# A change to a kernel

A Trainium2 kernel in raw Bass. Each change is traced through the code before it is run; then its result is given, and at the end why.

## The inputs

From the reference program:

~~~python
kernel_name = 'mk_audio_tower_d1_tok_audfeat768_r4_e4d5e6'
~~~

The reference program's inputs, by name, type and shape:

~~~text
x: float32 [128, 256, 192]
L0_tok_W_w: float32 [192, 192]
L0_tok_W_b: float32 [192]
L0_tok_b: float32 [192]
L0_tok_V_w: float32 [1, 192]
L0_tok_V_b: float32 [1]
L0_tok_P_w: float32 [192, 192]
L0_tok_P_b: float32 [192]
L0_attn_w_qkv: float32 [576, 192]
L0_attn_w_proj: float32 [192, 192]
L0_attn_b_proj: float32 [192]
L0_ffn_router_w: float32 [192, 4]
L0_ffn_router_b: float32 [4]
L0_ffn_w1: float32 [4, 192, 192]
L0_ffn_b1: float32 [4, 192]
L0_ffn_w2: float32 [4, 192, 192]
L0_ffn_b2: float32 [4, 192]
~~~

## The kernel

This version passes the check below. Parts that the changes do not touch are left out, as marked.

~~~python
import numpy as np
import concourse.bass as bass
from concourse import mybir
from contextlib import ExitStack
F32 = mybir.dt.float32
F16 = mybir.dt.float16
BF16 = mybir.dt.bfloat16
ALU = mybir.AluOpType
ACT = mybir.ActivationFunctionType
AX = mybir.AxisListType
C = 192
CA, CB = 128, 64
NT = 128
NP = 127
NS = 112
S = 256
HEADS, GRP, QUAD = 8, 2, 4
G8 = C // HEADS // 3
SCALE = float(C // HEADS) ** -0.5
EPS = 1e-5
NE = 4
HID = 192
HCH = NE * HID // 128
FAR = 2.0 ** 15
G = 4
SPLITS = (("wqkv", 512), ("wproj", C), ("wrouter", NE), ("w1", NE * HID))
def seen(count):
    return max(count, 0) if isinstance(count, int) else count
def within(x, n):
    return not isinstance(x, int) or 0 <= x < n
class Tensors:
    pass
def setup(nc, t, dram):
    with ExitStack() as ctx:
        sb = lambda name, shape, dt: ctx.enter_context(nc.sbuf_tensor(name, shape, dt))
        sem = lambda name: ctx.enter_context(nc.semaphore(name))
        splits = []
        for name, n in SPLITS:
            splits.append((name, [sb(f"{name}_{p}", [128, n], F32) for p in "abc"]))
        w2f = sb("w2f", [128, HCH, C], F32)
        b2f = sb("b2f", [128, C], F32)
        bprojf = sb("bprojf", [128, C], F32)
        wtf = [sb(f"wtf_{p}", [128, 2 * C], F32) for p in "ab"]
        btf, tokf = sb("btf", [128, 2 * C], F32), sb("tokf", [128, C], F32)
        loaded, zeroed, built, cleared, high = (sem(n) for n in ("weights_loaded", "zeroed", "matrices_built", "cleared", "high_made"))
        block = ctx.enter_context(nc.Block())
        loads = []
        for name, parts in splits:
            loads += [(w[:, :], dram[name][128 * k:128 * (k + 1), :]) for k, w in enumerate(parts)]
        loads += [(bprojf[:, :], dram["bproj"]), (b2f[:, :], dram["b2"]),
                  (wtf[0][:, :], dram["wt"][0:128, :]), (wtf[1][:, :], dram["wt"][128:256, :]), (btf[:, :], dram["bt"]), (tokf[:, :], dram["tok"]),
                  (t.vw[:, :], dram["vw"]), (t.vb[:, :], dram["vb"]),
                  (t.brouter[:, :], dram["brouter"]), (t.b1[:, :], dram["b1"]),
                  (w2f[:, :, :], dram["w2"].rearrange("(c p) d -> p c d", p=128))]
        @block.sync
        def _(sp):
            for dst, src in loads:
                sp.dma_start(dst, src).then_inc(loaded, 16)
            sp.wait_ge(loaded, 16 * len(loads))
        @block.gpsimd
        def _(pool):
            n = 0
            def diagonal(m, base, value=1.0):
                nonlocal n
                nc.gpsimd.memset(m[:, :], 0.0).then_inc(zeroed, 1)
                n += 1
                pool.wait_ge(zeroed, n)
                nc.gpsimd.affine_select(out=m[:, :], in_=m[:, :], compare_op=ALU.not_equal, fill=value, base=base,
                                        pattern=[[-1, 128]], channel_multiplier=1).then_inc(built, 1)
            diagonal(t.ident, 0)
            diagonal(t.below, -1)
            diagonal(t.above, 1)
            far = t.split["w1"][3][CB:128, :]
            pool.wait_ge(built, 3)
            nc.gpsimd.memset(far, FAR).then_inc(zeroed, 1)
            n += 1
            pool.wait_ge(zeroed, n)
            nc.gpsimd.affine_select(out=far, in_=far, compare_op=ALU.is_ge, fill=0.0, base=0,
                                    pattern=[[1, NE * HID]], channel_multiplier=-HID).then_inc(zeroed, 1)
            n += 1
            pool.wait_ge(zeroed, n)
            nc.gpsimd.affine_select(out=far, in_=far, compare_op=ALU.is_ge, fill=0.0, base=HID - 1,
                                    pattern=[[-1, NE * HID]], channel_multiplier=HID).then_inc(built, 1)
            pool.wait_ge(built, 4)
            nc.gpsimd.memset(t.half[:, :], -0.5)
            for e in range(NE):
                nc.gpsimd.memset(t.rank[:, :, e:e + 1], float(NE - e))
        @block.vector
        def _(dve):
            nc.vector.memset(t.bproj[:, :], 0.0).then_inc(cleared, 1)
            dve.wait_ge(loaded, 16 * len(loads))
            dve.wait_ge(cleared, 1)
            for name, (a, b, c) in splits:
                nc.vector.tensor_copy(t.split[name][0][:, :], a[:, :])
                nc.vector.tensor_copy(t.split[name][2][:, :], b[:, :])
                nc.vector.tensor_copy(t.third[name][:, :], c[:, :])
            nc.vector.tensor_copy(t.w2_hi[:, :, :], w2f[:, :, :])
            nc.vector.tensor_copy(t.b2[:, :], b2f[:, :])
            ahi, alo, both, low = t.wt
            nc.vector.tensor_copy(ahi[:, :], wtf[0][:, :])
            nc.vector.tensor_copy(both[0:CB, :], wtf[1][0:CB, :])
            nc.vector.tensor_copy(low[:, :], wtf[1][:, :])
            nc.vector.tensor_tensor(btf[CB:128, 0:C], btf[CB:128, 0:C], tokf[CB:128, :], ALU.add)
            nc.vector.tensor_copy(t.bproj[0:1, :], bprojf[0:1, :])
            nc.vector.tensor_copy(t.bproj[32:33, :], bprojf[32:33, :]).then_inc(high, 1)
            dve.wait_ge(high, 1)
            for name, (a, b, c) in splits:
                rows = CB if name == "w1" else 128
                nc.vector.tensor_tensor(t.split[name][1][:, :], a[:, :], t.split[name][0][:, :], ALU.subtract)
                nc.vector.tensor_tensor(t.split[name][3][0:rows, :], b[0:rows, :], t.split[name][2][0:rows, :], ALU.subtract)
            nc.vector.tensor_tensor(t.w2_lo[:, :, :], w2f[:, :, :], t.w2_hi[:, :, :], ALU.subtract)
            nc.vector.tensor_tensor(alo[:, :], wtf[0][:, :], ahi[:, :], ALU.subtract)
            nc.vector.tensor_tensor(both[CB:128, :], wtf[1][CB:128, :], low[CB:128, :], ALU.subtract).then_inc(high, 1)
            dve.wait_ge(high, 2)
            nc.vector.memset(low[CB:128, :], 0.0).then_inc(high, 1)
            dve.wait_ge(high, 3)
            nc.vector.tensor_copy(low[CB:CB + 1, :], btf[CB:CB + 1, :])
            nc.vector.tensor_copy(low[96:97, :], btf[96:97, :]).then_inc(high, 1)
            dve.wait_ge(high, 4)
            nc.vector.tensor_tensor(low[96:97, :], btf[96:97, :], low[96:97, :], ALU.subtract)
            nc.vector.tensor_tensor(t.b2[96:128, :], b2f[96:128, :], t.b2[96:128, :], ALU.subtract)
            nc.vector.tensor_tensor(t.bproj[32:33, :], bprojf[32:33, :], t.bproj[32:33, :], ALU.subtract)
def tokenize(nc, t, dram, NB):
    NG = NB // G
    with ExitStack() as ctx:
        sb = lambda name, shape, dt=F32: ctx.enter_context(nc.sbuf_tensor(name, shape, dt))
        ps = lambda name, shape, dt=F32: ctx.enter_context(nc.psum_tensor(name, shape, dt))
        sem = lambda name: ctx.enter_context(nc.semaphore(name))
        xt_a = sb("xt_a", [CA, 2, G, S])
        xt_b = sb("xt_b", [128, 2, G, S])
        xa_hi, xa_lo, xb_hi, xb_lo = (sb(n, [128, 2, G, S], F16) for n in ("xa_hi", "xa_lo", "xb_hi", "xb_lo"))
        zs = sb("zs", [128, 2, G, 2, C])
        tanhs = sb("tanhs", [128, 2, 2 * C])
        score = sb("score", [128, 2, G, 4])
        least = sb("least", [128, G])
        shifted = sb("shifted", [128, G, 4])
        expo = sb("expo", [128, G, 4])
        total = sb("total", [128, G])
        inv = sb("inv", [128, G])
        weight = sb("weight", [128, 2, G, 4])
# ... lines 141 to 158 left out
        act_split, pool_split = sem("act_split"), sem("pool_split")
        block = ctx.enter_context(nc.Block())
        def loop(eng, body):
            for i in range(-1, 3):
# ... lines 163 to 167 left out
            for i in range(3 + 2 * pairs, NG + 3):
                body(i, i % 2, i // 2)
        @block.sync
        def _(sp):
            xt_d = dram["xt"]
            def load_xt(g, par):
                if within(g, NG):
                    sp.wait_ge(pool_split, seen(g * 4 - 4))
                    for dst, lo, hi in ((xt_a[:, par], 0, CA), (xt_b[0:CB, par], CA, C), (xt_b[CB:128, par], CA, C)):
                        src = xt_d[bass.ds(g, 1), :, lo:hi, :].rearrange("g b c s -> c (g b) s")
                        sp.dma_start(dst, src).then_inc(xt_in[par], 16)
            def body(i, par, half):
                if isinstance(i, int) and i == -1:
                    load_xt(0, 0)
                load_xt(i + 2, par)
            loop(sp, body)
        @block.tensor
        def _(pe):
            pe.wait_ge(ones, 2)
            ahi, alo, both, low = t.wt
            def body(i, par, half):
                for k in range(G):
                    n, two = i * G + k, k % 2
                    if within(n, NB):
                        if k % 2 == 0:
                            pe.wait_ge(pool_split, seen(i * 4 + 2 + 2 * (k // 2)))
                        pe.wait_ge(act_z, seen(n - 1))
                        for odd in range(2):
                            o, cols = pa[two][:, odd, 0:2 * C], slice(odd * 128, (odd + 1) * 128)
                            nc.tensor.matmul(o, xa_hi[:, par, k, cols], ahi[:, :], start=True, stop=False)
                            nc.tensor.matmul(o, xa_hi[:, par, k, cols], alo[:, :], start=False, stop=False)
                            nc.tensor.matmul(o, xa_lo[:, par, k, cols], ahi[:, :], start=False, stop=False)
                            nc.tensor.matmul(o, xb_hi[:, par, k, cols], both[:, :], start=False, stop=False)
                            last = nc.tensor.matmul(o, xb_lo[:, par, k, cols], low[:, :], start=False, stop=True)
                        last.then_inc(pe_a, 1)
                    if k == 0 and within(i - 1, NG):
                        pe.wait_ge(dve_score, seen(i * G))
                        nc.tensor.matmul(p_down, t.below[:, :], score[:, 1 - par, :, 0:2],
                                         start=True, stop=True).then_inc(pe_down, 1)
                    if k == 2 and within(i - 1, NG):
                        pe.wait_ge(dve_weight, seen(i))
                        nc.tensor.matmul(p_up, t.above[:, :], weight[:, 1 - par, :, 2:4],
                                         start=True, stop=True).then_inc(pe_up, 1)
                    u = n - 2 * G
                    if within(u, NB):
                        pe.wait_ge(dve_band, seen(u + 1))
                        pe.wait_ge(act_h, seen(u - 1))
                        for odd in range(2):
                            last = nc.tensor.matmul(ph[two][:, 0:C], band[:, two, odd, :], zs[:, par, k, odd, :],
                                                    start=(odd == 0), stop=(odd == 1))
                        last.then_inc(pe_h, 1)
            loop(pe, body)
        @block.scalar
        def _(act):
            def split(i, par, half, k):
                if within(i + 1, NG):
                    two = slice(k // 2 * 2, k // 2 * 2 + 2)
                    if k == 0:
                        act.wait_ge(xt_in[1 - par], seen((half + par) * 48 + 48))
                        act.wait_ge(pe_a, seen(i * G))
                    if k % 2 == 0:
                        nc.scalar.activation(xa_hi[:, 1 - par, two, :], xt_a[:, 1 - par, two, :], ACT.Copy).then_inc(act_split, 1)
                    else:
                        nc.scalar.activation(xb_hi[:, 1 - par, two, :], xt_b[:, 1 - par, two, :], ACT.Copy).then_inc(act_split, 1)
            def body(i, par, half):
                for k in range(G):
                    n, two = i * G + k, k % 2
                    if within(n, NB):
                        act.wait_ge(pe_a, seen(n + 1))
                        act.wait_ge(dve_score, seen(n - 1))
                        nc.scalar.activation(tanhs[:, two, :].rearrange("p (o c) -> p o c", o=2), pa[two][:, :, 0:C], ACT.Tanh).then_inc(act_tanh, 1)
                        act.wait_ge(pe_h, seen(n - 2 * G + 1))
                        nc.scalar.activation(zs[:, par, k, :, :], pa[two][:, :, C:2 * C], ACT.Copy).then_inc(act_z, 1)
                    split(i, par, half, k)
                    if k == 1 and within(i - 1, NG):
                        act.wait_ge(dve_shifted, seen(i))
                        nc.scalar.activation(expo[:, :, :], shifted[:, :, :], ACT.Exp).then_inc(act_exp, 1)
                    u = n - 2 * G - 1
                    if within(u, NB):
                        act.wait_ge(pe_h, seen(u + 1))
                        nc.scalar.activation(t.h[:, bass.ds(u * C, C)], ph[1 - two][:, 0:C], ACT.Copy).then_inc(act_h, 1)
            loop(act, body)
        @block.vector
        def _(dve):
            nc.vector.tensor_copy(vw, t.vw[:, :])
            nc.vector.tensor_copy(below, t.below[:, :])
            nc.vector.memset(xb_lo[CB:128, :, :, :], 1.0).then_inc(ones, 1)
            nc.vector.memset(expo[:, :, :], 0.0).then_inc(ones, 1)
            dve.wait_ge(ones, 2)
            def softmax(i, par, step):
                g = i - 1
                if not within(g, NG):
                    return
                if step == 0:
                    dve.wait_ge(pe_down, seen(i))
                    nc.vector.tensor_copy(score[:, par, :, 2:4], p_down.rearrange("p (b l) -> p b l", l=2))\
                        .then_inc(dve_right, 1)
                    dve.wait_ge(dve_right, seen(2 * i - 1))
                    nc.vector.tensor_reduce(least[:, :], score[:, par, :, :], AX.X, ALU.max, negate=True).then_inc(dve_right, 1)
                    dve.wait_ge(dve_right, seen(2 * i))
                    nc.vector.tensor_tensor(shifted[:, :, :], score[:, par, :, :],
                                            least[:, :].unsqueeze(2).broadcast_to([128, G, 4]), ALU.add).then_inc(dve_shifted, 1)
                elif step == 1:
                    dve.wait_ge(act_exp, seen(i))
                    nc.vector.tensor_reduce(total[:, :], expo[:, :, :], AX.X, ALU.add).then_inc(dve_total, 1)
                    dve.wait_ge(dve_total, seen(2 * i - 1))
                    nc.vector.reciprocal(inv[:, :], total[:, :]).then_inc(dve_total, 1)
                    dve.wait_ge(dve_total, seen(2 * i))
                    nc.vector.tensor_tensor(weight[:, par, :, :], expo[:, :, :],
                                            inv[:, :].unsqueeze(2).broadcast_to([128, G, 4]), ALU.mult).then_inc(dve_weight, 1)
                elif step == 2:
                    dve.wait_ge(pe_up, seen(i))
                    nc.vector.tensor_copy(weight_up[:, par, :, :], p_up.rearrange("p (b l) -> p b l", l=2))\
                        .then_inc(dve_up, 1)
            def body(i, par, half):
                for k in range(G):
                    n, two = i * G + k, k % 2
                    u = n - 2 * G + 1
                    if within(u, NB):
                        up, kk = (par, k + 1) if k < G - 1 else (1 - par, 0)
                        dve.wait_ge(pool_diag, seen(u + 1))
                        dve.wait_ge(pe_h, seen(u - 1))
                        if k == G - 1:
                            dve.wait_ge(dve_up, seen(i))
                        for odd in range(2):
                            last = nc.vector.scalar_tensor_tensor(out=band[:, 1 - two, odd, :], in0=below,
                                                                  scalar=weight_up[:, up, kk, odd:odd + 1],
                                                                  in1=diag[:, 1 - two, odd, :], op0=ALU.mult, op1=ALU.add)
                        last.then_inc(dve_band, 1)
                    if within(n, NB):
                        dve.wait_ge(act_tanh, seen(n + 1))
                        for odd in range(2):
                            last = nc.vector.tensor_tensor_reduce(out=tanhs[:, two, odd * C:(odd + 1) * C], in0=tanhs[:, two, odd * C:(odd + 1) * C],
                                                                  in1=vw, scale=1.0, scalar=t.vb[:, 0:1], op0=ALU.mult,
                                                                  op1=ALU.add, accum_out=score[:, par, k, odd:odd + 1])
                        last.then_inc(dve_score, 1)
                    softmax(i, 1 - par, k)
                    u = n - 2 * G - 1
                    if within(u, NB):
                        dve.wait_ge(act_h, seen(u + 1))
                        nc.vector.bn_stats(t.stats[:, bass.ds(u * 6, 6)], t.h[:, bass.ds(u * C, C)]).then_inc(dve_stats, 1)
            loop(dve, body)
        @block.gpsimd
        def _(pool):
            def body(i, par, half):
                for k in range(G):
                    n, two = i * G + k, k % 2
                    u = n - 2 * G + 1
                    if within(u, NB):
                        up, kk = (par, k + 1) if k < G - 1 else (1 - par, 0)
                        if k == G - 1:
                            pool.wait_ge(dve_weight, seen(i))
                        pool.wait_ge(dve_band, seen(u - 1))
                        if k % 2 == 0 and within(i + 1 - (k == 0), NG):
                            pool.wait_ge(pool_split, seen(i * 4 + 4 + k))
                        nc.gpsimd.tensor_tensor(diag[:, 1 - two, :, :], t.ident[:, :].unsqueeze(1).broadcast_to([128, 2, 128]),
                                                weight[:, up, kk, 0:2].unsqueeze(2).broadcast_to([128, 2, 128]), ALU.mult)\
                            .then_inc(pool_diag, 1)
                    if within(i + 1, NG):
                        both = slice(k // 2 * 2, k // 2 * 2 + 2)
                        pool.wait_ge(act_split, seen(i * 4 + 5 + k))
                        if k % 2 == 0:
                            pool.wait_ge(pool_split, seen(i * 4 + 4 + k))
                            nc.gpsimd.tensor_tensor(xa_lo[:, 1 - par, both, :], xt_a[:, 1 - par, both, :], xa_hi[:, 1 - par, both, :], ALU.subtract)\
                                .then_inc(pool_split, 1)
                        else:
                            if within(u, NB):
                                pool.wait_ge(pool_diag, seen(u + 1))
                            nc.gpsimd.tensor_tensor(xb_lo[0:CB, 1 - par, both, :], xt_b[0:CB, 1 - par, both, :], xb_hi[0:CB, 1 - par, both, :],
                                                    ALU.subtract).then_inc(pool_split, 1)
            loop(pool, body)
def norm_terms(nc, t, NB, name):
    with ExitStack() as ctx:
        sb = lambda n, shape: ctx.enter_context(nc.sbuf_tensor(name + n, shape, F32))
        step, var_made, root_made = (ctx.enter_context(nc.semaphore(name + n)) for n in ("step", "var_made", "root_made"))
        mean, gap, sq, var = (sb(x, [128, NB]) for x in ("mean", "gap", "sq", "var"))
        st = t.stats[:, 0:6 * NB].rearrange("p (b s) -> p b s", s=6)
        block = ctx.enter_context(nc.Block())
        @block.vector
        def _(dve):
            nc.vector.tensor_tensor(mean[:, :], st[:, :, 1], st[:, :, 4], ALU.add)
            nc.vector.tensor_tensor(gap[:, :], st[:, :, 1], st[:, :, 4], ALU.subtract)
            nc.vector.tensor_tensor(var[:, :], st[:, :, 2], st[:, :, 5], ALU.add).then_inc(step, 1)
            dve.wait_ge(step, 1)
            nc.vector.tensor_tensor(sq[:, :], gap[:, :], gap[:, :], ALU.mult)
            nc.vector.tensor_scalar(var[:, :], var[:, :], 1.0 / C, EPS, ALU.mult, ALU.add).then_inc(step, 1)
            dve.wait_ge(step, 2)
            nc.vector.scalar_tensor_tensor(out=var[:, :], in0=sq[:, :], scalar=0.25, in1=var[:, :],
                                           op0=ALU.mult, op1=ALU.add).then_inc(var_made, 1)
            dve.wait_ge(root_made, 1)
            nc.vector.scalar_tensor_tensor(out=t.shift[:, 0:NB], in0=mean[:, :], scalar=-0.5, in1=t.rstd[:, 0:NB],
                                           op0=ALU.mult, op1=ALU.mult)
        @block.gpsimd
        def _(pool):
            pool.wait_ge(var_made, 1)
            nc.gpsimd.tensor_tensor(t.rstd[:, 0:NB], var[:, :], t.half[:, 0:NB], ALU.pow).then_inc(root_made, 1)
def attend(nc, t, NB):
    with ExitStack() as ctx:
        sb = lambda name, shape, dt=F32: ctx.enter_context(nc.sbuf_tensor(name, shape, dt))
        ps = lambda name, shape, dt=F32: ctx.enter_context(nc.psum_tensor(name, shape, dt))
        sem = lambda name: ctx.enter_context(nc.semaphore(name))
        U = 4
        NQ, NK = 3 * HEADS, 3 * HEADS
        K0 = NQ * 32
        scaled, moved = sb("scaled", [128, C]), sb("moved", [128, 1])
        hn = sb("hn", [128, C])
        hx = sb("hx", [128, 2, 2 * C], F16)
        ay = sb("ay", [128, 2 * C], F16)
        att = sb("att", [128, C])
        xt = sb("xt", [128, 3, 128], F16)
        yt = sb("yt", [128, 3, 128], F16)
        raw = sb("raw", [128, 5 * HEADS, G8])
        qk = sb("qk", [128, 2, K0 + NK * 32], F16)
        vn = sb("vn", [128, U, 3 * HEADS * 32])
        kt = sb("kt", [128, U, 3, GRP, 128], F16)
        qt = sb("qt", [128, 2, 2, GRP, 128], F16)
        qm = sb("qm", [128, 2, 3, GRP, 128], F16)
        top = sb("tops", [128, 2, QUAD, 10])
        probs = sb("probs", [128, 2, HEADS, 768])
        ot = sb("ot", [128, 3, 128])
        inv = sb("att_inv", [128, 3, HEADS])
        one = sb("one", [128, 1])
        ones16 = sb("ones16", [128, 128], F16)
        p_ma = ps("p_maxa", [128, 8, 128])
        p_mb = ps("p_maxb", [128, 4, 128])
        p_s = [ps("p_s0", [128, 4, 128]), ps("p_s1", [128, 4, 128])]
        p_s5 = ps("p_s5", [128, 4, 128])
        p_o = ps("p_o", [128, 4, 128])
        p_z = ps("p_z", [128, 512])
        def slots(ring, first, n):
            return qk[:, ring, first:first + n * 32].rearrange("p (s d) -> p s d", d=32)
        consts, zeros, sp_ready = sem("consts"), sem("zeros"), sem("sp_ready")
        pool_scaled, pool_xhi, pool_x = sem("pool_scaled"), sem("pool_xhi"), sem("pool_x")
        pool_yhi, pool_y = sem("pool_yhi"), sem("pool_y")
        pool_khigh, pool_k, pool_qhigh, pool_q, pool_q5 = (sem(n) for n in ("pool_khigh", "pool_k", "pool_qhigh", "pool_q", "pool_q5"))
        dma_x, dma_k, dma_q, dma_y, dma_qm = (sem(n) for n in ("dma_x", "dma_k", "dma_q", "dma_y", "dma_qm"))
        pe_qkv, act_qk, act_v = sem("pe_qkv"), sem("act_qk"), sem("act_v")
        pe_fc = [sem(f"pe_fc{u}") for u in range(4)]
        pe_ma = [sem(f"pe_ma{u}") for u in range(4)]
        pe_mb = [sem(f"pe_mb{u}") for u in range(4)]
        dve_ma = [sem(f"dve_ma{u}") for u in range(4)]
        dve_mb = [sem(f"dve_mb{u}") for u in range(4)]
        dve_min = sem("dve_min")
        pe_half = [sem(f"pe_half{u}") for u in range(4)]
        pe_s1 = [sem(f"pe_s1{u}") for u in range(4)]
        pe_s0 = [sem(f"pe_s0{u}") for u in range(4)]
        act_e5, act_e1, act_e0 = ([sem(f"act_e{n}{u}") for u in range(4)] for n in (5, 1, 0))
        pe_pv = sem("pe_pv")
        act_ot, pe_on, dve_inv, dve_att = sem("act_ot"), sem("pe_on"), sem("dve_inv"), sem("dve_att")
        pe_proj, dve_h = sem("pe_proj"), sem("dve_h")
        block = ctx.enter_context(nc.Block())
        def loop(eng, body):
            for i in range(-4, 3):
# ... lines 421 to 425 left out
            for i in range(3 + U * rounds, NB + 3):
                body(i, i % U)
        @block.sync
        def _(sp):
            def ready(signal, count):
                sp.wait_ge(signal, count)
                sp.sem_inc(sp_ready, 1)
            def body(i, r):
                if within(i + 3, NB):
                    ready(pool_x, seen(i + 4))
                    if within(i + 2, NB):
                        ready(pe_qkv, seen(i + 3))
                    sp.dma_start_transpose(xt[:, :, :], hx[:, (r + 1) % 2, :]).then_inc(dma_x, 16)
                if within(i + 2, NB):
                    ready(pool_k, seen(i + 3))
                    if within(i - 2, NB):
                        ready(pe_s0[3], seen(i - 1))
                    sp.dma_start_transpose(kt[:, (r + 2) % U].rearrange("p k g n -> p (k g) n"), qk[:, r % 2, K0:K0 + 768]).then_inc(dma_k, 16)
                    ready(pool_q, seen(i + 3))
                    if within(i, NB):
                        ready(pe_ma[1], seen(i + 1))
                        ready(pe_mb[1], seen(i + 1))
                    sp.dma_start_transpose(qt[:, r % 2].rearrange("p k g n -> p (k g) n"), qk[:, r % 2, 0:512]).then_inc(dma_q, 16)
                if within(i - 2, NB):
                    ready(pool_y, seen(i - 1))
                    if within(i - 3, NB):
                        ready(pe_proj, seen(i - 2))
                    sp.dma_start_transpose(yt[:, :, :], ay[:, :]).then_inc(dma_y, 16)
                if within(i + 1, NB):
                    ready(dve_min, seen(i + 2))
                    ready(pool_q5, seen(i + 2))
                    if within(i - 1, NB):
                        ready(pe_s0[3], seen(i))
                    sp.dma_start_transpose(qm[:, (r + 1) % 2].rearrange("p v g n -> p (v g) n"), qk[:, (r + 1) % 2, 0:768]).then_inc(dma_qm, 16)
            loop(sp, body)
        def z_reader(i, use):
            while not isinstance(i, int) or i >= -4:
                i, use = (i, 0) if use else (i - 1, 1)
                if use == 0 and within(i + 3, NB):
                    return act_v, i + 4
                if use == 1 and within(i - 2, NB):
                    return dve_h, i - 1
            return consts, 0
        @block.tensor
        def _(pe):
            pe.wait_ge(consts, 3)
# ... lines 472 to 479 left out
                def score(o, j, kind, versions):
                    return nc.tensor.matmul(o, kt[full(j), r, kind, g, :], qm[full(j), r % 2, versions, g, :],
                                            start=True, stop=True, skip_group_check=True)
                def maximum(o, j, kind, cols):
                    return nc.tensor.matmul(o, qt[short(j), rq, kind, gm, :], kt[short(j), rk, cols, gm, :],
                                            start=True, stop=True, skip_group_check=True)
# ... lines 486 to 527 left out
            def qkv(i):
                if within(i + 3, NB):
                    pe.wait_ge(dma_x, seen(16 * (i + 4)))
                    pe.wait_ge(*z_reader(i, 0))
                    rows(p_z[:, :], xt, "wqkv").then_inc(pe_qkv, 1)
            def proj(i):
                if within(i - 2, NB):
                    pe.wait_ge(dma_y, seen(16 * (i - 1)))
                    pe.wait_ge(*z_reader(i, 1))
                    rows(p_z[:, 0:C], yt, "wproj", t.bproj).then_inc(pe_proj, 1)
# ... lines 538 to 553 left out
            def outputs_t(i):
                if within(i - 1, NB):
                    pe.wait_ge(act_ot, seen(i))
                    for x in range(3):
                        last = nc.tensor.transpose(p_o[:, x, :], ot[:, x, :], t.ident[:, :])
                    last.then_inc(pe_on, 1)
# ... lines 560 to 574 left out
            loop(pe, body)
        @block.scalar
        def _(act):
            def exponentials(i, r, u):
                if within(i, NB):
                    h = 2 * u
                    act.wait_ge(pe_s1[u], seen(i + 1))
                    nc.scalar.activation(probs[:, r % 2, h + 1, 0:512], p_s[1][:, :, :].rearrange("p x n -> p (x n)"), ACT.Exp,
                                         scale=SCALE).then_inc(act_e1[u], 1)
                    act.wait_ge(pe_half[u], seen(2 * i + 2))
                    nc.scalar.activation(probs[:, r % 2, h:h + 2, 512:768],
                                         p_s5[:, :, :].rearrange("p (h x) n -> p h (x n)", h=2), ACT.Exp, scale=SCALE).then_inc(act_e5[u], 1)
                    act.wait_ge(pe_s0[u], seen(i + 1))
                    nc.scalar.activation(probs[:, r % 2, h, 0:512], p_s[0][:, :, :].rearrange("p x n -> p (x n)"), ACT.Exp,
                                         scale=SCALE).then_inc(act_e0[u], 1)
            def body(i, r):
                exponentials(i, r, 0)
                exponentials(i, r, 1)
                if within(i - 1, NB):
                    act.wait_ge(pe_pv, seen(i))
                    nc.scalar.activation(ot[:, :, :], p_o[:, 0:3, :], ACT.Copy).then_inc(act_ot, 1)
                exponentials(i, r, 2)
                if within(i + 3, NB):
                    act.wait_ge(pe_qkv, seen(i + 4))
                    if within(i + 2, NB):
                        act.wait_ge(pool_q, seen(i + 3))
                    nc.scalar.activation(raw[:, :, :].rearrange("p s d -> p (s d)"), p_z[:, 0:320], ACT.Copy).then_inc(act_qk, 1)
                    nc.scalar.activation(vn[:, (r + 3) % U, :].rearrange("p (s d) -> p s d", d=32)[:, :, 0:G8],
                                         p_z[:, 320:512].rearrange("p (s d) -> p s d", d=G8), ACT.Copy).then_inc(act_v, 1)
                exponentials(i, r, 3)
            loop(act, body)
        @block.vector
        def _(dve):
            nc.vector.memset(qk[:, :, :].rearrange("p m n -> p (m n)"), 0.0)
            nc.vector.memset(vn[:, :, :].rearrange("p m n -> p (m n)"), 0.0).then_inc(zeros, 1)
            nc.vector.memset(ones16[:, :], 1.0).then_inc(consts, 1)
            dve.wait_ge(zeros, 1)
            for ring in range(2):
                last = nc.vector.memset(slots(ring, K0, NK)[:, :, 24:25], 1.0)
            last.then_inc(consts, 1)
            nc.vector.memset(vn[:, :, :].rearrange("p m (s d) -> p (m s) d", d=32)[:, :, G8:G8 + 1], 1.0).then_inc(consts, 1)
            def maxima(i, r, u):
                bm, pair = (i + 1, 2 + (1 - u)) if u < 2 else (i + 2, 1 - (u - 2))
                q = (r + 1) % 2 if u < 2 else r % 2
                if within(bm, NB):
                    dve.wait_ge(pe_ma[u], seen(bm + 1))
                    nc.vector.tensor_reduce(top[:, q, pair, 4:10], p_ma[:, 0:6, 0:NP], AX.X, ALU.max, negate=True).then_inc(dve_ma[u], 1)
                    dve.wait_ge(pe_mb[u], seen(bm + 1))
                    nc.vector.tensor_reduce(top[:, q, pair, 0:4], p_mb[:, :, 0:NP], AX.X, ALU.max, negate=True).then_inc(dve_mb[u], 1)
            def body(i, r):
                maxima(i, r, 0)
                if within(i - 3, NB):
                    dve.wait_ge(dve_h, seen(i - 2))
                    nc.vector.bn_stats(t.stats[:, bass.ds((i - 3) * 6, 6)], t.h[:, bass.ds((i - 3) * C, C)])
                maxima(i, r, 1)
                if within(i + 1, NB):
                    dve.wait_ge(dve_mb[1], seen(i + 2))
                    got = top[:, (r + 1) % 2]
                    four = got[:, :, 0:8].rearrange("p a (e k) -> p a e k", e=2)
                    fifth = got[:, :, 8:10]
                    low = [slots((r + 1) % 2, 256 * x, HEADS)[:, :, 24].rearrange("p (a e) -> p a e", e=2) for x in range(3)]
                    nc.vector.tensor_tensor(low[0], four[:, :, :, 0], four[:, :, :, 1], ALU.min)
                    nc.vector.tensor_tensor(low[1], four[:, :, :, 2], fifth, ALU.min)
                    nc.vector.tensor_tensor(low[2], four[:, :, :, 3], fifth, ALU.min).then_inc(dve_min, 1)
                maxima(i, r, 2)
                if within(i - 1, NB):
                    dve.wait_ge(pe_on, seen(i))
                    on = p_o[:, 0:3, :].rearrange("p x (h d) -> p x h d", d=16)
                    nc.vector.reciprocal(inv[:, :, :], on[:, :, :, G8]).then_inc(dve_inv, 1)
                    dve.wait_ge(dve_inv, seen(i))
                    dve.wait_ge(pool_y, seen(i - 1))
                    nc.vector.tensor_tensor(att[:, :].rearrange("p (x h d) -> p x h d", x=3, d=G8), on[:, :, :, 0:G8],
                                            inv[:, :, :].unsqueeze(3).broadcast_to([128, 3, HEADS, G8]), ALU.mult).then_inc(dve_att, 1)
                maxima(i, r, 3)
                if within(i - 2, NB):
                    b = i - 2
                    dve.wait_ge(pe_proj, seen(b + 1))
                    nc.vector.tensor_tensor(t.h[:, bass.ds(b * C, C)], p_z[:, 0:C], t.h[:, bass.ds(b * C, C)], ALU.add).then_inc(dve_h, 1)
            loop(dve, body)
        @block.gpsimd
        def _(pool):
            nc.gpsimd.memset(one[:, :], 1.0)
            def halves(i, r):
                ring, both = (r + 1) % 2, 2 * HEADS
                q, k = slots(ring, 0, NQ), slots(ring, K0, NK)
                twice = lambda v, n: v.unsqueeze(2).broadcast_to([128, n, 2, G8])
                times = lambda n: one[:, :].unsqueeze(2).unsqueeze(3).broadcast_to([128, n, 2, G8])
                pool.wait_ge(act_qk, seen(i + 4))
                if within(i + 1, NB):
                    pool.wait_ge(dma_k, seen(16 * (i + 2)))
                nc.gpsimd.tensor_tensor(k[:, :, 0:16].rearrange("p s (z d) -> p s z d", z=2), twice(raw[:, both:, :], NK), times(NK), ALU.mult)\
                    .then_inc(pool_khigh, 1)
                pool.wait_ge(pool_khigh, seen(i + 4))
                nc.gpsimd.tensor_tensor(k[:, :, 16:24], raw[:, both:, :], k[:, :, 0:8], ALU.subtract).then_inc(pool_k, 1)
                if within(i + 1, NB):
                    pool.wait_ge(dma_qm, seen(16 * (i + 2)))
                nc.gpsimd.tensor_tensor(q[:, 0:both, :].rearrange("p s (z d) -> p s z d", z=2)[:, :, :, 0:G8],
                                        twice(raw[:, 0:both, :], both), times(both), ALU.mult).then_inc(pool_qhigh, 1)
                pool.wait_ge(pool_qhigh, seen(i + 4))
                nc.gpsimd.tensor_tensor(q[:, 0:both, 8:16], raw[:, 0:both, :], q[:, 0:both, 0:8], ALU.subtract).then_inc(pool_q, 1)
                pool.wait_ge(pool_q, seen(i + 4))
                nc.gpsimd.tensor_tensor(q[:, both:NQ, 0:24], q[:, HEADS:both, 0:24],
                                        one[:, :].unsqueeze(2).broadcast_to([128, HEADS, 24]), ALU.mult).then_inc(pool_q5, 1)
            def body(i, r):
                if within(i + 4, NB):
                    b = i + 4
                    nc.gpsimd.tensor_tensor(scaled[:, :], t.h[:, bass.ds(b * C, C)], t.rstd[:, bass.ds(b, 1)].broadcast_to([128, C]), ALU.mult)
                    nc.gpsimd.tensor_copy(moved[:, :], t.shift[:, bass.ds(b, 1)]).then_inc(pool_scaled, 1)
                    pool.wait_ge(pool_scaled, seen(b + 1))
                    nc.gpsimd.tensor_tensor(hn[:, :], scaled[:, :], moved[:, :].broadcast_to([128, C]), ALU.add)
                    if within(i + 2, NB):
                        pool.wait_ge(dma_x, seen(16 * (i + 3)))
                    nc.gpsimd.tensor_tensor(hx[:, r % 2, 0:C], scaled[:, :], moved[:, :].broadcast_to([128, C]), ALU.add).then_inc(pool_xhi, 1)
                    pool.wait_ge(pool_xhi, seen(b + 1))
                    nc.gpsimd.tensor_tensor(hx[:, r % 2, C:2 * C], hn[:, :], hx[:, r % 2, 0:C], ALU.subtract).then_inc(pool_x, 1)
                if within(i + 3, NB):
                    halves(i, r)
                if within(i - 1, NB):
                    pool.wait_ge(dve_att, seen(i))
                    if within(i - 2, NB):
                        pool.wait_ge(dma_y, seen(16 * (i - 1)))
                    nc.gpsimd.tensor_tensor(ay[:, 0:C], att[:, :], one[:, :].broadcast_to([128, C]), ALU.mult).then_inc(pool_yhi, 1)
                    pool.wait_ge(pool_yhi, seen(i))
                    nc.gpsimd.tensor_tensor(ay[:, C:2 * C], att[:, :], ay[:, 0:C], ALU.subtract).then_inc(pool_y, 1)
            loop(pool, body)
def feed_forward(nc, t, dram, NB):
    NG = NB // G
    NW = G * NT
    U = 4
    with ExitStack() as ctx:
        sb = lambda name, shape, dt=F32: ctx.enter_context(nc.sbuf_tensor(name, shape, dt))
        ps = lambda name, shape, dt=F32: ctx.enter_context(nc.psum_tensor(name, shape, dt))
        sem = lambda name: ctx.enter_context(nc.semaphore(name))
# ... lines 708 to 721 left out
        one = sb("f_one", [128, 1])
# ... lines 723 to 736 left out
        stored = [sem("stored_even"), sem("stored_odd")]
        block = ctx.enter_context(nc.Block())
        def loop(eng, body):
            for i in range(-2, 3):
# ... lines 741 to 745 left out
            for i in range(3 + U * rounds, NG + 1):
                body(i, i % U, (i - 1) // 2)
        @block.sync
        def _(sp):
            def ready(signal, count):
                sp.wait_ge(signal, count)
                sp.sem_inc(sp_ready, 1)
            def body(i, r, half):
                if within(i - 1, NG):
                    ready(dve_y, seen(i * G))
                    for lo, hi in ((0, NS), (NS, NP)):
                        dst = dram["out"][bass.ds(i - 1, 1), :, lo:hi, :].rearrange("g b p d -> p (g b) d")
                        sp.dma_start(dst, out_sb[lo:hi, (r - 1) % 2, :, :]).then_inc(stored[(r - 1) % 2], 16)
                if within(i + 1, NG):
                    ready(dve_pick, seen(i + 2))
                    ready(pool_x, seen((i + 2) * G))
                    if within(i - 1, NG):
                        ready(pe_w[HCH - 1], seen(i))
                        ready(pe_w2[0], seen(i))
                    sp.dma_start_transpose(pkt[:, (r + 1) % 2], pk[:, (r + 1) % U].rearrange("p g n -> p (g n)")).then_inc(dma_pk, 16)
                if within(i + 2, NG):
                    ready(pool_x, seen((i + 3) * G))
                    if within(i - 2, NG):
                        ready(pe_w[HCH - 1], seen(i - 1))
                    sp.dma_start_transpose(xt[:, (r + 2) % U].rearrange("p g k n -> p (g k) n"),
                                           hx[:, r % 2].rearrange("p g n -> p (g n)")).then_inc(dma_x, 16)
            loop(sp, body)
            for par in range(2):
                sp.wait_ge(stored[par], 32 * ((NG + 1 - par) // 2))
        @block.tensor
        def _(pe):
            (wa, wal, wb, wbl), wc = t.split["w1"], t.third["w1"]
# ... lines 778 to 807 left out
            def down(g, ring, c):
                if within(g, NG):
# ... lines 810 to 820 left out
                    if c < HCH - 1:
                        last.then_inc(pe_w2[c], 1)
            def body(i, r, half):
                for c in range(HCH):
                    up(i, r, c)
# ... lines 826 to 831 left out
            loop(pe, body)
        @block.scalar
        def _(act):
            def norm(i, k):
                n = (i + 2) * G + k
                if within(i + 2, NG):
                    act.wait_ge(pool_x, seen(n - 1))
                    nc.scalar.activation(hn[:, k % 2, :], t.h[:, bass.ds(n * C, C)], ACT.Identity,
                                         scale=t.rstd[:, bass.ds(n, 1)], bias=t.shift[:, bass.ds(n, 1)]).then_inc(act_ln, 1)
            def body(i, r, half):
                for c in range(HCH):
                    if c < G:
                        norm(i, c)
                    if within(i, NG):
                        act.wait_ge(pe_w[c], seen(i + 1))
                        if c >= 2:
                            act.wait_ge(dve_lo[c - 2], seen(i + 1))
                        else:
                            act.wait_ge(dve_lo[c + HCH - 2], seen(i))
                        nc.scalar.activation(gel[:, c % 2, :], p_w[c % 3][:, :], ACT.Gelu, bias=t.b1[:, c:c + 1]).then_inc(act_g[c], 1)
                        act.wait_ge(act_g[c], seen(i + 1))
                        if c >= 3:
                            act.wait_ge(pe_w2[c - 3], seen(i + 1))
                        elif c < 2:
                            act.wait_ge(pe_w2[c + 3], seen(i))
                        else:
                            act.wait_ge(pe_y, seen(i * G))
                        nc.scalar.activation(ghi[:, c % 3, :], gel[:, c % 2, :], ACT.Copy).then_inc(act_hi[c], 1)
            loop(act, body)
        @block.vector
        def _(dve):
            nc.vector.memset(pk[:, :, :, :].rearrange("p r g n -> p (r g n)"), 0.0).then_inc(consts, 1)
            def low(i, c):
                if within(i, NG):
                    dve.wait_ge(act_hi[c], seen(i + 1))
                    nc.vector.tensor_tensor(glo[:, c % 3, :], gel[:, c % 2, :], ghi[:, c % 3, :], ALU.subtract).then_inc(dve_lo[c], 1)
            def choose(i, r):
                g1 = i + 2
                if not within(i + 1, NG):
                    return
                spread = lambda v: v.unsqueeze(2).broadcast_to([128, G, NE])
                dve.wait_ge(pe_log, seen(g1))
                nc.vector.tensor_tensor(logit[:, :, :], p_log[:, :, :], t.brouter[:, :, :], ALU.add).then_inc(steps[0], 1)
                dve.wait_ge(steps[0], seen(g1))
                nc.vector.tensor_reduce(top[:, :], logit[:, :, :], AX.X, ALU.max).then_inc(steps[1], 1)
                dve.wait_ge(steps[1], seen(g1))
                nc.vector.tensor_tensor(ranked[:, :, :], logit[:, :, :], spread(top[:, :]), ALU.is_equal).then_inc(steps[2], 1)
                dve.wait_ge(steps[2], seen(g1))
                nc.vector.tensor_tensor(ranked[:, :, :], ranked[:, :, :], t.rank[:, :, :], ALU.mult).then_inc(steps[3], 1)
                dve.wait_ge(steps[3], seen(g1))
                nc.vector.tensor_reduce(best[:, :], ranked[:, :, :], AX.X, ALU.max).then_inc(steps[4], 1)
                dve.wait_ge(steps[4], seen(g1))
                if within(i - 3, NG):
                    dve.wait_ge(dma_pk, seen(16 * (i - 2)))
                both = pk[:, (r + 1) % U, :, 68:124].rearrange("p g (z e) -> p g z e", z=2)[:, :, :, 0:NE]
                nc.vector.tensor_tensor(both, ranked[:, :, :].unsqueeze(2).broadcast_to([128, G, 2, NE]),
                                        best[:, :].unsqueeze(2).unsqueeze(3).broadcast_to([128, G, 2, NE]), ALU.is_equal)\
                    .then_inc(steps[5], 1)
                dve.wait_ge(steps[5], seen(g1))
                nc.vector.tensor_scalar(pk[:, (r + 1) % U, :, 64:68], pk[:, (r + 1) % U, :, 68:72], -1.0, FAR, ALU.add, ALU.mult)\
                    .then_inc(dve_pick, 1)
            def output(i, r, half, k):
                if within(i - 1, NG):
                    n = (i - 1) * G + k
                    dve.wait_ge(pe_y, seen(n + 1))
                    dve.wait_ge(pool_x, seen(n + 1))
                    if k == 0:
                        dve.wait_ge(stored[(r - 1) % 2], seen(half * 32))
                    nc.vector.tensor_tensor(out_sb[:, (r - 1) % 2, k, :], p_y[k][:, 0:C], res[:, (r - 1) % U, k, :], ALU.add)\
                        .then_inc(dve_y, 1)
            def body(i, r, half):
                low(i, 0)
                choose(i, r)
                low(i, 1)
                for k in range(G):
                    output(i, r, half, k)
                for c in range(2, HCH):
                    low(i, c)
            loop(dve, body)
        @block.gpsimd
        def _(pool):
            nc.gpsimd.memset(one[:, :], 1.0).then_inc(consts, 1)
            pool.wait_ge(consts, 2)
            def body(i, r, half):
                if not within(i + 2, NG):
                    return
                for k in range(G):
                    n = (i + 2) * G + k
                    ring = (r + 2) % U
                    x = hx[:, r % 2, k, :]
                    pool.wait_ge(act_ln, seen(n + 1))
                    if k == 0 and within(i, NG):
                        pool.wait_ge(dma_x, seen(16 * (i + 1)))
                    if k == 0 and within(i - 2, NG):
                        pool.wait_ge(dma_pk, seen(16 * (i - 1)))
                        pool.wait_ge(dve_y, seen((i - 1) * G))
                    nc.gpsimd.tensor_tensor(x[:, 0:C], hn[:, k % 2, :], one[:, :].broadcast_to([128, C]), ALU.mult).then_inc(pool_hi, 1)
                    nc.gpsimd.tensor_tensor(res[:, ring, k, :], t.h[:, bass.ds(n * C, C)], hn[:, k % 2, :], ALU.add)
                    nc.gpsimd.tensor_tensor(pk[:, ring, k, 0:CB], hn[:, k % 2, CA:C], one[:, :].broadcast_to([128, CB]), ALU.mult)
                    pool.wait_ge(pool_hi, seen(n + 1))
                    nc.gpsimd.tensor_tensor(x[:, C:2 * C], hn[:, k % 2, :], x[:, 0:C], ALU.subtract).then_inc(pool_x, 1)
            loop(pool, body)
def audio_tower(nc, dram, NB):
    t = Tensors()
    with ExitStack() as ctx:
        sb = lambda name, shape, dt=F32: ctx.enter_context(nc.sbuf_tensor(name, shape, dt))
        t.h = sb("h", [128, NB * C])
        t.stats = sb("stats", [128, NB * 6])
        t.rstd = sb("rstd", [128, NB])
        t.shift = sb("shift", [128, NB])
        t.half = sb("half", [128, NB])
        t.ident = sb("ident", [128, 128])
        t.rank = sb("rank", [128, G, NE])
        t.vb = sb("vb", [128, 1])
        t.bproj = sb("bproj", [128, C], F16)
        t.brouter = sb("brouter", [128, G, NE])
        t.b1 = sb("b1", [128, HCH])
        t.w2_hi, t.w2_lo = (sb(n, [128, HCH, C], F16) for n in ("w2_hi", "w2_lo"))
        t.b2 = sb("b2", [128, C], F16)
        t.split = {name: [sb(f"{name}_{p}", [128, n], F16) for p in ("ahi", "alo", "bhi", "blo")] for name, n in SPLITS}
        t.third = {name: sb(name + "_chi", [128, n], F16) for name, n in SPLITS}
        with ExitStack() as first:
            own = lambda name, shape: first.enter_context(nc.sbuf_tensor(name, shape, F32))
            t.below, t.above = own("below", [128, 128]), own("above", [128, 128])
            half = lambda name, shape: first.enter_context(nc.sbuf_tensor(name, shape, F16))
            t.wt = [half("wt_" + n, [128, 2 * C]) for n in ("ahi", "alo", "both", "low")]
            t.vw = own("vw", [128, C])
            setup(nc, t, dram)
            tokenize(nc, t, dram, NB)
        norm_terms(nc, t, NB, "first_")
        attend(nc, t, NB)
        norm_terms(nc, t, NB, "second_")
        feed_forward(nc, t, dram, NB)
def kernel(x, L0_tok_W_w, L0_tok_W_b, L0_tok_b, L0_tok_V_w, L0_tok_V_b, L0_tok_P_w, L0_tok_P_b,
           L0_attn_w_qkv, L0_attn_w_proj, L0_attn_b_proj, L0_ffn_router_w, L0_ffn_router_b,
           L0_ffn_w1, L0_ffn_b1, L0_ffn_w2, L0_ffn_b2):
    import concourse.bacc as bacc
    from concourse.bass_utils import run_bass_kernel_spmd
    x = np.asarray(x)
    NB = x.shape[0]
    arr = {}
    arr["xt"] = x.reshape(NB // G, G, 128, 2, C).transpose(0, 1, 4, 3, 2).reshape(NB // G, G, C, S)
    wt = np.concatenate([np.asarray(L0_tok_W_w).T, np.asarray(L0_tok_P_w).T], axis=1)
    arr["wt"] = np.concatenate([wt, wt[CA:]])
    arr["bt"] = np.broadcast_to(np.concatenate([np.asarray(L0_tok_W_b), np.asarray(L0_tok_P_b)]), (128, 2 * C))
    arr["tok"] = np.broadcast_to(np.asarray(L0_tok_b), (128, C))
    arr["vw"] = np.broadcast_to(np.asarray(L0_tok_V_w).reshape(1, C), (128, C))
    arr["vb"] = np.broadcast_to(np.asarray(L0_tok_V_b).reshape(1, 1), (128, 1))
    w = np.asarray(L0_attn_w_qkv).reshape(3, HEADS, 3, G8, C).transpose(4, 0, 2, 1, 3).reshape(C, 3 * C)
    v = w[:, 2 * C:].reshape(C, 3, GRP, QUAD, G8).transpose(0, 1, 3, 2, 4).reshape(C, C)
    arr["wqkv"] = np.concatenate([w[:, C // 3:2 * C], v], axis=1)
    arr["wproj"] = np.asarray(L0_attn_w_proj).T.reshape(3, GRP, QUAD, G8, C).transpose(0, 2, 1, 3, 4).reshape(C, C)
    arr["bproj"] = np.broadcast_to(np.asarray(L0_attn_b_proj).reshape(1, C), (128, C))
    arr["wrouter"] = np.asarray(L0_ffn_router_w)
    arr["brouter"] = np.broadcast_to(np.asarray(L0_ffn_router_b).reshape(1, 1, NE), (128, G, NE))
    arr["w1"] = np.asarray(L0_ffn_w1).transpose(1, 0, 2).reshape(C, NE * HID)
    arr["b1"] = np.asarray(L0_ffn_b1).reshape(HCH, 128).T
    arr["w2"] = np.asarray(L0_ffn_w2).reshape(NE * HID, C)
    b2 = np.asarray(L0_ffn_b2)
    arr["b2"] = np.zeros((128, C), b2.dtype)
    arr["b2"][68:68 + NE] = b2
    arr["b2"][96:96 + NE] = b2
    for name, _ in SPLITS:
        w = arr[name]
        arr[name] = np.concatenate([w[:CA], w[CA:], w[:CB], w[CB:]])
    arr = {n: np.ascontiguousarray(a) for n, a in arr.items()}
    nc = bacc.Bacc("TRN2", target_bir_lowering=False, num_devices=1)
    dram = {n: nc.dram_tensor("in_" + n, a.shape, mybir.dt.from_np(a.dtype), kind="ExternalInput").ap() for n, a in arr.items()}
    dram["out"] = nc.dram_tensor("out", (NB // G, G, NP, C), F32, kind="ExternalOutput").ap()
# ... lines 1001 to 1004 left out
~~~

## The check

Each version is built for the chip and then run in the instruction-level simulator with its race detector on. The run must end, and the outputs must be finite and agree with the reference within bounds. A version can fail by a data race, a semaphore race, a deadlock, NaN or inf, wrong values, a read of memory that it has not written, or a refusal by the build. The simulator fills memory that was never written with NaN and refuses most reads of bytes that still belong to an earlier tile.

## Change 1, to the kernel above

~~~diff
--- before.py
+++ after.py
@@ -82,7 +82,6 @@
             nc.gpsimd.affine_select(out=far, in_=far, compare_op=ALU.is_ge, fill=0.0, base=HID - 1,
                                     pattern=[[-1, NE * HID]], channel_multiplier=HID).then_inc(built, 1)
             pool.wait_ge(built, 4)
-            nc.gpsimd.memset(t.half[:, :], -0.5)
             for e in range(NE):
                 nc.gpsimd.memset(t.rank[:, :, e:e + 1], float(NE - e))
         @block.vector
@@ -340,12 +339,11 @@
     with ExitStack() as ctx:
         sb = lambda n, shape: ctx.enter_context(nc.sbuf_tensor(name + n, shape, F32))
         step, var_made, root_made = (ctx.enter_context(nc.semaphore(name + n)) for n in ("step", "var_made", "root_made"))
-        mean, gap, sq, var = (sb(x, [128, NB]) for x in ("mean", "gap", "sq", "var"))
+        mean, gap, sq, var, root, near = (sb(x, [128, NB]) for x in ("mean", "gap", "sq", "var", "root", "near"))
         st = t.stats[:, 0:6 * NB].rearrange("p (b s) -> p b s", s=6)
         block = ctx.enter_context(nc.Block())
         @block.vector
         def _(dve):
-            nc.vector.tensor_tensor(mean[:, :], st[:, :, 1], st[:, :, 4], ALU.add)
             nc.vector.tensor_tensor(gap[:, :], st[:, :, 1], st[:, :, 4], ALU.subtract)
             nc.vector.tensor_tensor(var[:, :], st[:, :, 2], st[:, :, 5], ALU.add).then_inc(step, 1)
             dve.wait_ge(step, 1)
@@ -354,13 +352,24 @@
             dve.wait_ge(step, 2)
             nc.vector.scalar_tensor_tensor(out=var[:, :], in0=sq[:, :], scalar=0.25, in1=var[:, :],
                                            op0=ALU.mult, op1=ALU.add).then_inc(var_made, 1)
+            nc.vector.tensor_tensor(mean[:, :], st[:, :, 1], st[:, :, 4], ALU.add)
             dve.wait_ge(root_made, 1)
+            nc.vector.reciprocal(near[:, :], root[:, :]).then_inc(step, 1)
+            dve.wait_ge(step, 3)
+            nc.vector.tensor_tensor(sq[:, :], near[:, :], near[:, :], ALU.mult).then_inc(step, 1)
+            dve.wait_ge(step, 4)
+            nc.vector.scalar_tensor_tensor(out=gap[:, :], in0=sq[:, :], scalar=-0.5, in1=var[:, :],
+                                           op0=ALU.mult, op1=ALU.mult).then_inc(step, 1)
+            dve.wait_ge(step, 5)
+            nc.vector.scalar_tensor_tensor(out=t.rstd[:, 0:NB], in0=gap[:, :], scalar=1.5, in1=near[:, :],
+                                           op0=ALU.add, op1=ALU.mult).then_inc(step, 1)
+            dve.wait_ge(step, 6)
             nc.vector.scalar_tensor_tensor(out=t.shift[:, 0:NB], in0=mean[:, :], scalar=-0.5, in1=t.rstd[:, 0:NB],
                                            op0=ALU.mult, op1=ALU.mult)
-        @block.gpsimd
-        def _(pool):
-            pool.wait_ge(var_made, 1)
-            nc.gpsimd.tensor_tensor(t.rstd[:, 0:NB], var[:, :], t.half[:, 0:NB], ALU.pow).then_inc(root_made, 1)
+        @block.scalar
+        def _(act):
+            act.wait_ge(var_made, 1)
+            nc.scalar.activation(root[:, :], var[:, :], ACT.Sqrt).then_inc(root_made, 1)
 def attend(nc, t, NB):
     with ExitStack() as ctx:
         sb = lambda name, shape, dt=F32: ctx.enter_context(nc.sbuf_tensor(name, shape, dt))
@@ -939,7 +948,6 @@
         t.stats = sb("stats", [128, NB * 6])
         t.rstd = sb("rstd", [128, NB])
         t.shift = sb("shift", [128, NB])
-        t.half = sb("half", [128, NB])
         t.ident = sb("ident", [128, 128])
         t.rank = sb("rank", [128, G, NE])
         t.vb = sb("vb", [128, 1])
~~~

### Trace

1. The diff, hunk by hunk.
 - `setup`, gpsimd: the memset of `t.half` to -0.5 goes.
 - `norm_terms` allocation: two more F32 tensors `[128, NB]`, `root` and `near`, beside `mean, gap, sq, var`.
 - `norm_terms`, vector: the `mean` add moves from first place to after the instruction that raises `var_made`.
 - `norm_terms`, vector: after `root_made`, a reciprocal, a square, and two `scalar_tensor_tensor` are added. `step` now runs to 6, and the last of the four writes `t.rstd`.
 - `norm_terms`: the gpsimd body with `ALU.pow` goes. A scalar body with `ACT.Sqrt` writes `root` and raises `root_made`.
 - `audio_tower`: the allocation of `t.half` goes.

2. Removed name. Printed uses of `t.half` were the memset and the pow operand, and both leave with the allocation. The local `half` in `audio_tower` is a lambda, and `half` in the loops is a counter, so neither refers to that tensor. The removed memset had no increment. `pool.wait_ge(built, 4)` stays before the `t.rank` memsets, so no count changes in `setup`.

3. Values of `step`, by hand, for the "first_" call. The DVE issues `gap`, then `var` (+1, value 1), then waits for 1. It issues `sq`, then `var` scaled (+1, value 2), then waits for 2. The combined `var` raises `var_made` to 1. `mean` follows with no increment. After `root_made` >= 1: reciprocal (3), wait 3; square (4), wait 4; `gap` (5), wait 5; `t.rstd` (6), wait 6; `t.shift`. Each wait has exactly one possible last increment, all from the DVE, and each threshold equals the number of increments issued so far. There is no loop here, so first and last trips are the same. The "second_" call allocates its own names. Can a leftover value of a recycled semaphore matter? The old code already left `step` at 2 and `var_made` at 1, and waited for 1 from the start in the second call; had the second call got the same semaphores with their leftovers, `dve.wait_ge(step, 1)` would already have gone wrong. The larger final value 6 leaves that question as it was in the old code.

4. Cross-engine cycle. ACT waits for `var_made` >= 1, raised by the DVE before it waits on `root_made`. ACT then raises `root_made` once with the Sqrt. The chain is DVE, ACT, DVE, with no return edge ahead of the producer. It ends.

5. Does `mean` arrive before the read in `t.shift`? `mean[:, :]` is written after the `var_made` instruction and carries no increment. The Trainium skill's VectorE page warns that consecutive dependent DVE operations may see stale data, and that a semaphore or one intervening DVE operation removes it. Between `mean` and its reader stand four DVE instructions, and the waits for 3 to 6 follow increments of later instructions. The skill's PSUM page describes the VectorE queue as strict FIFO, so the wait for 3 comes after the reciprocal, itself behind `mean`. The same shape is used for `sq`, which has no increment but is covered by the following `var` at `step` 2. Closed by `dve.wait_ge(step, 3)`.

6. Moved source reads. `mean` reads `st[:, :, 1]` and `st[:, :, 4]`, the means from `bn_stats`. Nothing in this block writes `t.stats`; the later writer is in `attend`, in another block. Moving the read later inside the block therefore meets no new writer.

7. Is `var` stable while ACT reads it? The last write to `var` is the instruction with `var_made`, and ACT's wait orders the read after it. During the Sqrt the DVE only writes `mean`. The new write to `gap` reads `var`, and nothing writes it. The DVE read of `var` for `gap` is itself after its own write through `var_made`, the Sqrt and `root_made`.

8. Reused buffers. `sq` is rewritten by `near * near`; its old value was read by the combined `var`, complete once `var_made` was seen by ACT and `root_made` returned. `gap` is rewritten at `step` 5; its old readers were `gap * gap`, behind the wait for 2. Both write-after-read cases have a semaphore path.

9. New reads and their writers. `root` is written by ACT, then read after `root_made`. `near` is written by the reciprocal, read after 3 and again in the `t.rstd` instruction after 5. `sq` is read after 4, `gap` after 5, `t.rstd` after 6. All have shape `[128, NB]`, and the slice `t.rstd[:, 0:NB]` matches. No byte is read before its write.

10. Arithmetic. With v = variance plus EPS and y = `near` = 1/sqrt(v): `gap` = (y*y * -0.5) * v, and `t.rstd` = (`gap` + 1.5) * y = y(1.5 - 0.5*v*y*y). That is one Newton step for v^-0.5. Sample: v = 4, y = 0.5 gives `gap` = -0.5, result 1.0 * 0.5 = 0.5. With y off by a relative e, the result is off by about 1.5e², so even sqrt's loose table error is squared away; the measured 58 ULP is about 7e-6, squared about 5e-11. What remains is fp32 rounding. Could that flip the router's top expert? It is a difference of a few units in the last place, comparable to any fp32 rstd, and no evidence separates it from the pow result.

11. NaN or inf. Can v be zero? `tensor_scalar` adds EPS = 1e-5, and the squared gap is not negative. At v = 1e-5, root is about 3.16e-3, y about 316, y*y about 1e5, product with v about 1, all finite. Partition 127 follows the same formula with the same statistics that pow consumed.

12. Legality. The Sqrt reads and writes SBUF in F32 with immediate arguments left default, as the Exp in `tokenize` does. The ScalarE page of the Trainium skill steers away from Rsqrt and Reciprocal there and prescribes a VectorE reciprocal and Sqrt. Table loads are inserted by the compiler; the skill describes them placed before every activation that needs one. The DVE operations all have SBUF inputs on partition 0, so no differing start quadrants. Immediate scalars with `mult` and `add` match the forms already present.

13. Phase boundaries. `t.rstd` was a Pool write and is now a DVE write earlier than `t.shift`, whose own write has no increment and is consumed in `attend` by Pool and in `feed_forward` by ACT. Both rely on the block end; `t.rstd` additionally completes before the wait for 6. In the second call the rewrite of `t.rstd` comes after the `attend` block that read it.

14. Space. Permanent use falls by 4*NB bytes per partition. `norm_terms` grows by 8*NB, at a moment when `tokenize` and `attend` tensors are not allocated. `attend` alone holds `probs` at 49152 bytes, against six columns of 4*NB here. No pressure.

15. Weighing. No fault was found. The riskiest new access is the `mean` read in `t.shift` after its write lost a direct semaphore, closed by `dve.wait_ge(step, 3)` behind the later reciprocal. Next is the reuse of `gap`, closed by `dve.wait_ge(step, 2)`. Residual doubt lies in the simulator's treatment of the Sqrt and in router sensitivity. The forecast is that the version passes.

Verdict before the run: it passes the check (chance of passing: 93 in 100).

### Result

The version passed the check. It also gave the right result on a Trainium2 chip.

## Why change 1 passed

A near version failed with a data race:

~~~text
RaceCondition: Serialization hazard (Pool instruction with Q7 core 0 writing SBUF partitions 64-79 then Pool instruction with Q7 core 4 writing SBUF partitions 64-79): the earlier instruction is Pool instruction #14 and engine Pool is only synchronized with Pool instructions through #13 when the current instruction issues; two Q7 cores both reading, or both writing, the same 16 SBUF partitions at the same time can corrupt data and hang the Pool engine (seen on trn2 hardware). Make the Pool engine wait for the earlier instruction's completion before it issues the current one.
Earlier instruction:
[cut]
~~~

From that version to this one:

~~~diff
--- before.py
+++ after.py
@@ -82,4 +82,5 @@
             nc.gpsimd.affine_select(out=far, in_=far, compare_op=ALU.is_ge, fill=0.0, base=HID - 1,
                                     pattern=[[-1, NE * HID]], channel_multiplier=HID).then_inc(built, 1)
+            pool.wait_ge(built, 4)
             for e in range(NE):
                 nc.gpsimd.memset(t.rank[:, :, e:e + 1], float(NE - e))
~~~

The place that could most easily have broken is the Pool tail of `setup`. `far` is `t.split["w1"][3][CB:128, :]`, so its operand starts at partition 64. Q7 cores count from an operand's start, so core 0 writes partitions 64-79 in the last `affine_select`. The `t.rank` memsets start at partition 0, and there core 4 writes 64-79. The tensors differ, but the partitions are shared.

The rule comes from the message: two Q7 cores must not both write the same 16 partitions at once, and Pool must wait for the earlier instruction. The Trainium skill's GPSIMD page agrees that consecutive Pool instructions are no barrier between cores.

The retained `pool.wait_ge(built, 4)` closes it. `built` gets three increments from `diagonal` and the fourth from that last `affine_select`, so the memsets issue only after it completes. Removing the `t.half` memset makes the first `t.rank` memset the new neighbour behind the same wait. The near version lacked exactly this line. Its message, core 0 then core 4 on 64-79, fits that pair; #14 is likely the last `affine_select`.

In `norm_terms`, the chain `var_made`, `root_made`, then `step` 3 to 6 orders each new read after its writer. The Newton step gives v^-0.5, and the simulator and chip results bear it out.

The trace in hindsight. The forecast was right. Step 5, with steps 7 to 10, settled the new arithmetic and its ordering. Step 2 saw that `pool.wait_ge(built, 4)` stays, but used it only for counts; the move from start partition 64 to start 0 between neighbouring Pool instructions was never examined, so the real risk stayed open. Step 15 is false in "its write lost a direct semaphore": `mean` had no increment before the change either, and was covered by the following `var` increment of `step`. Its "riskiest new access" was also not where the near version broke. The result settles the doubts about Sqrt in the simulator and about router sensitivity for the tested inputs. No step's finding rested on left-out lines.

To carry over. When a Pool instruction between others is removed, compare the start partitions of its new neighbours: if different Q7 cores would write the same 16 partitions, a completion wait or an explicit drain must stand between them even when the tensors differ.
